# A change to a kernel

A Trainium2 kernel in raw Bass. Each change is traced through the code before it is run; then its result is given, and at the end why.

## The inputs

The reference program's inputs, by name, type and shape:

~~~text
x: float32 [16, 512, 512]
ctx_768: float32 [16, 120, 384]
g_xattn: float32 [1]
g_ffn: float32 [1]
L0_xattn_Wq: float32 [512, 512]
L0_xattn_bq: float32 [512]
L0_xattn_Wk: float32 [384, 512]
L0_xattn_bk: float32 [512]
L0_xattn_Wv: float32 [384, 512]
L0_xattn_bv: float32 [512]
L0_xattn_Wo: float32 [512, 512]
L0_xattn_bo: float32 [512]
L0_ffn_weight_q: int8 [512, 512]
L0_ffn_weight_scale: float32 [512]
L0_ffn_bias: float32 [512]
~~~

## The kernel

This version passes the check below. Parts that the changes do not touch are left out, as marked.

~~~python
from contextlib import ExitStack
import numpy as np
import concourse.bass as bass
from concourse import mybir
ALU = mybir.AluOpType
ACT = mybir.ActivationFunctionType
AX = mybir.AxisListType
F32 = mybir.dt.float32
F32R = mybir.dt.float32r
BF16 = mybir.dt.bfloat16
I8 = mybir.dt.int8
I32 = mybir.dt.int32
P = 128
HEADS = 16
DH = 32
ROWG = P // DH
BANK = 512
# ... lines 18 to 21 left out
def nth(n, per, k=0):
    return n * per + k + 1
def gated_layer(nc, x, x_t, ctx_t, consts_f32, consts_bf16, consts_pick, g_xattn, g_ffn, wq, bq, wk, bk, wv, bv, wo, bo,
                wq8, w_scale, w_bias, out):
    B, S, D = x.shape
    PAIRS, _, CT, KEYS2 = ctx_t.shape
    KEYS = KEYS2 // 2
    QT = S // P
    DT = D // P
    SCALE = float(DH) ** -0.5
    assert S == BANK and D == BANK and QT == 4 and DT == 4 and HEADS == DT * ROWG and B == 2 * PAIRS and B >= 4
    x_v = x.rearrange("b (t p) d -> b t p d", t=QT)
    out_v = out.rearrange("b (t p) d -> b t p d", t=QT)
    rstd_rows = nc.dram_tensor("rstd_rows", (2, S), F32).ap()
    rstd_v = rstd_rows.rearrange("h (p t) -> h p t", t=QT)
    q_rows = nc.dram_tensor("q_rows", (DT, 2, P, S), F32).ap()
    k_rows = nc.dram_tensor("k_rows", (2, 2, DT, P, KEYS2), F32).ap()
    with ExitStack() as ctx:
        def sb(name, shape, dt=F32):
            return ctx.enter_context(nc.sbuf_tensor(name, shape, dt))
        def ps(name, shape, dt=F32):
            return ctx.enter_context(nc.psum_tensor(name, shape, dt))
        def sem(name):
            return ctx.enter_context(nc.semaphore(name))
        ident_r = sb("ident_r", [P, P], F32R)
        ident_b = sb("ident_b", [P, P], BF16)
        ones_f = sb("ones_f", [P, DH])
# ... lines 49 to 61 left out
        rstd_b = sb("rstd_b", [P, S])
        xt = sb("xt", [P, DT, S])
        xt_hi, xt_lo = sb("xt_hi", [P, DT, S], F32R), sb("xt_lo", [P, DT, S], F32R)
        ctx_sb = sb("ctx_sb", [P, CT, KEYS2])
        ctx_hi, ctx_lo = sb("ctx_hi", [P, CT, KEYS2], F32R), sb("ctx_lo", [P, CT, KEYS2], F32R)
        q_sb = [sb(f"q_sb{i}", [P, S]) for i in range(2)]
        q_parts, k_parts = sb("q_parts", [P, 2, S], F32R), sb("k_parts", [P, 2, KEYS2], F32R)
        q_stack = [sb(f"q_stack{i}", [P, ROWG, S], F32R) for i in range(2)]
# ... lines 70 to 74 left out
        probs = sb("probs", [P, ROWG, S])
        inv_sum = sb("inv_sum", [P, S])
        on = sb("on", [P, S])
        with nc.sbuf_tensor("u_tail", [P, CT, D], F32) as u_tail:
            pass
        o_hi0, o_lo0 = sb("o_hi0", [P, DT - 1, S], F32R), sb("o_lo0", [P, DT - 1, S], F32R)
        with nc.sbuf_tensor("wk_stage", [P, CT, D], F32) as wk_stage:
            pass
        o_hi1, o_lo1 = sb("o_hi1", [P, DT - 1, S], F32R), sb("o_lo1", [P, DT - 1, S], F32R)
        o_hi_end, o_lo_end = sb("o_hi_end", [P, S], F32R), sb("o_lo_end", [P, S], F32R)
# ... lines 85 to 96 left out
        pv_ps, sum_ps = ps("pv_ps", [P, BANK]), ps("sum_ps", [P, BANK])
# ... lines 98 to 106 left out
        x_landed = [sem(f"x_landed{t}") for t in range(2)]
        rstd_stored, rstd_landed = sem("rstd_stored"), sem("rstd_landed")
        rstd_spread, rstd0_copied, rstd_copied = sem("rstd_spread"), sem("rstd0_copied"), sem("rstd_copied")
        ident_ready, q0_scaled = sem("ident_ready"), sem("q0_scaled")
        x1st_landed = [sem(f"x1st_landed{t}") for t in range(2, QT)]
        r_landed = [[sem(f"r_landed{i}{t}") for t in range(QT)] for i in range(2)]
        out_stored = [[sem(f"out_stored{i}{t}") for t in range(QT)] for i in range(2)]
        consts_ready, pick_ready, gates_ready = sem("consts_ready"), sem("pick_ready"), sem("gates_ready")
        wq_mean, wq_centred = sem("wq_mean"), sem("wq_centred")
        wq_hi_done, wq_lo_done = sem("wq_hi_done"), sem("wq_lo_done")
        wv_hi_done, wv_lo_done = sem("wv_hi_done"), sem("wv_lo_done")
        wk_hi_done, wk_lo_done = sem("wk_hi_done"), sem("wk_lo_done")
        wo_gated, wo_hi_done, wo_lo_done = sem("wo_gated"), sem("wo_hi_done"), sem("wo_lo_done")
        rows_ready, bias_folded = sem("rows_ready"), sem("bias_folded")
        x_stats, x_mean, x_pool = sem("x_stats"), sem("x_mean"), sem("x_pool")
        x_scaled, xt_hi_done, x_split = sem("x_scaled"), sem("xt_hi_done"), sem("x_split")
        ctx_hi_done, ctx_split = sem("ctx_hi_done"), sem("ctx_split")
        k_done, k_ready = sem("k_done"), sem("k_ready")
        q_done, q_ready = sem("q_done"), sem("q_ready")
        q_hi_done, q0_split, q_split = sem("q_hi_done"), sem("q0_split"), sem("q_split")
        k_hi_done, k0_split, k_split = sem("k_hi_done"), sem("k0_split"), sem("k_split")
        q_stored, q_stacked = [sem(f"q_stored{j}") for j in range(DT)], [sem(f"q_stacked{i}") for i in range(2)]
        k_stored, k_stacked = [sem(f"k_stored{h}") for h in range(2)], [sem(f"k_stacked{h}") for h in range(2)]
        max_spread = sem("max_spread")
        v_done, v_ready = sem("v_done"), sem("v_ready")
        a_done, max_done = sem("a_done"), sem("max_done")
        max_hi_done, max_split = sem("max_hi_done"), sem("max_split")
        max_turned, max_copied = sem("max_turned"), sem("max_copied")
        s_done, p_ready, pv_done = sem("s_done"), sem("p_ready"), sem("pv_done")
        sum_done = sem("sum_done")
        log_done, inv_ready = sem("log_done"), sem("inv_ready")
        o_norm, o_hi_done, o_split = sem("o_norm"), sem("o_hi_done"), sem("o_split")
        xb_ready = sem("xb_ready")
        proj_done, x1_ready = sem("proj_done"), sem("x1_ready")
        x1_stats, x1_mean, x1_pool = sem("x1_stats"), sem("x1_mean"), sem("x1_pool")
        cen_ready, amax_done, q_units, q_steps = (sem(k) for k in ("cen_ready", "amax_done", "q_units", "q_steps"))
        xs_ready = sem("xs_ready")
        scaled, z_ready = sem("scaled"), sem("z_ready")
        z_turned, zt_ready = sem("z_turned"), sem("zt_ready")
        ffn_done, u_ready = sem("ffn_done"), sem("u_ready")
        x1b_ready, out_ready = sem("x1b_ready"), sem("out_ready")
        o_last_split, last_pool, last_steps = sem("o_last_split"), sem("last_pool"), sem("last_steps")
        last_xs = sem("last_xs")
        last_turned, last_zt, last_out = sem("last_turned"), sem("last_zt"), sem("last_out")
        last_stored = sem("last_stored")
        block = ctx.enter_context(nc.Block())
        x0_stage = [x_in[:, 0], x_in[:, 1], on[:], u_sb[:]]
        wq_stage, wv_stage, wo_stage = probs, x1[1][:, 0:CT], x1[0]
        mean_of, rstd0, ident_stage = inv_sum[:, 0:P], inv_sum, rstd_b[:, 0:P]
        w8_stage = u_sb[:].bitcast(I8)
        ADDED_LAST = (1, 2, 3)
        REST = 5
        MAX_HI, MAX_LO = slice(P - 2 * HEADS, P - HEADS), slice(P - HEADS, P)
        STRIPS = [slice(r * DH, (r + 1) * DH) for r in range(ROWG)]
        def is_batch(n):
            return 0 <= n < B
        def k_of(i):
            return i // 2 * 2 + 2
        def keys_of(n):
            return slice((n % 2) * KEYS, (n % 2 + 1) * KEYS)
# ... lines 167 to 170 left out
        def stores_of(n, j):
            return 16 * (n + 1 + (j == DT - 1))
# ... lines 173 to 195 left out
        @block.sync
        def _(sp):
            def load(landed, dst, src):
                sp.dma_start(dst, src).then_inc(landed, 16)
            def rows(w):
                return w.rearrange("(c p) n -> p c n", p=P)
            def load_x(n, t):
                if n == 1 and t >= 2:
                    load(x1st_landed[t - 2], cen[:, t - 2, 0:D], x_v[n, t])
                else:
                    sp.wait_ge(x_stats, nth(0, QT, t) if n == 1 else nth(n, QT, t) - 2)
                    load(x_landed[t % 2], x_in[:, t % 2], x_v[n, t])
            def load_xt(n):
# ... lines 209 to 212 left out
                load(xt_landed, xt[:], x_t[n])
# ... lines 214 to 216 left out
            def load_rstd(n):
                sp.wait_ge(rstd_stored, 16 * (n - 1))
                sp.wait_ge(x_scaled, nth(n - 2, DT, 3))
                load(rstd_landed, rstd_b[:], rstd_rows[n % 2].partition_broadcast(P))
            def load_residual(n, t):
# ... lines 222 to 226 left out
                load(r_landed[n % 2][t], x1_of(n)[:, t], x_v[n, t])
            def load_ctx(pair):
# ... lines 229 to 232 left out
                load(ctx_landed, ctx_sb[:], ctx_t[pair])
            def store_q(n, j):
                sp.wait_ge(*split_of(n, j))
                if n > 0:
                    sp.wait_ge(q_stacked[j % 2], 48 * nth(n - 1, 2, j // 2))
                if n == 0 and j == DT - 1:
                    for part, tile in enumerate(q_parts_of(n, j)):
                        sp.dma_start(q_rows[j, part], tile.bitcast(F32)).then_inc(q_stored[j], 16)
                else:
                    both = q_parts if n > 0 or j == 0 else (o_hi1, o_lo1)[j - 1]
                    sp.dma_start(q_rows[j].rearrange("h p s -> p h s"), both[:, 0:2].bitcast(F32)).then_inc(q_stored[j], 16)
            def stack_q(n, j):
                sp.wait_ge(q_stored[j], stores_of(n, j))
                if n > 0 or j >= 2:
                    sp.wait_ge(s_done, nth(n, DT, j) - 2)
                for block, part in enumerate((0, 1, 0)):
                    load(q_stacked[j % 2], q_stack[j % 2][STRIPS[block]].bitcast(F32),
                         q_rows[j, part].rearrange("(r d) s -> d r s", d=DH))
# ... lines 251 to 259 left out
            def stack_k(n, h):
                sp.wait_ge(k_stored[h], 16 * nth(n // 2, 2, 1))
                if n > 0:
                    sp.wait_ge(s_done, nth(n - 1, DT, 2 * h + 1))
                heads = slice(h * HEADS // 2, (h + 1) * HEADS // 2)
                for block, part in enumerate((0, 0, 1)):
                    rows_of = k_rows[n // 2 % 2, part, 2 * h:2 * h + 2].rearrange("j (r d) k -> d (j r) k", d=DH)
                    load(k_stacked[h], k_stack[STRIPS[block], heads].bitcast(F32), rows_of[:, :, keys_of(n)])
# ... lines 268 to 270 left out
            for c in range(DT):
                load(wq_landed[c], wq_stage[:, c], rows(wq)[:, c])
            load_ctx(0)
            load(wk_landed[0], wk_stage[:, :, 0:D // 2], rows(wk)[:, :, 0:D // 2])
            load(wk_landed[1], wk_stage[:, :, D // 2:D], rows(wk)[:, :, D // 2:D])
            load_xt(0)
            for t in range(QT):
                load(x0_landed[t], x0_stage[t], x_v[0, t])
            load(bk_landed, bk_c[:], bk)
            load(bq_landed, bq_c[:], bq)
            load(gates_landed, gates[:, 0:1], g_xattn.partition_broadcast(P))
            load(gates_landed, gates[:, 1:2], g_ffn.partition_broadcast(P))
            for t in range(QT):
                load_x(1, t)
            load(wv_landed, wv_stage, rows(wv))
            load(wo_landed, wo_stage[:], rows(wo))
            load(bv_landed, bv_c[:], bv)
# ... lines 288 to 291 left out
            store_k(0, 1)
            store_q(0, 0)
            load_x(2, 1)
            stack_k(0, 0)
            stack_q(0, 0)
            store_q(0, 1)
            store_k(0, 2)
            store_k(0, 3)
            load(rest_landed, u_sb[:].bitcast(I32), rows(wq8))
            stack_q(0, 1)
            stack_k(0, 1)
            store_q(0, 2)
            store_q(0, 3)
            load_x(2, 2)
            load_x(2, 3)
            load(rest_landed, gbo_r[:], bo.partition_broadcast(P))
            stack_q(0, 2)
            store_q(1, 0)
            load(rest_landed, gws_r[:], w_scale.partition_broadcast(P))
            load(rest_landed, gbias_r[:], w_bias.partition_broadcast(P))
            load(rest_landed, ident_b[:], consts_bf16)
            load_x(3, 0)
            load_x(3, 1)
            store_rstd(2)
            load_rstd(2)
            load_xt(2)
            def step(i):
                e, b, n, f = i - 2, i + 1, i + 2, i + 3
                if i > 0:
                    stack_q(i, 2)
                if is_batch(e):
                    store(e, 0)
                if i > 0 and is_batch(b):
                    store_q(b, 0)
                if i > 0 and is_batch(f):
                    load_x(f, 2)
                if i > 0:
                    load_residual(i, 0)
                stack_q(i, 3)
                if is_batch(e):
                    store(e, 1)
                if is_batch(b):
                    store_q(b, 1)
                if i == 0:
                    load_x(f, 2)
                if is_batch(f):
                    load_x(f, 3)
                if is_batch(b):
                    stack_k(b, 0)
                if i > 0:
                    load_residual(i, 1)
                if is_batch(b):
                    stack_q(b, 0)
                if is_batch(k_of(i)):
                    store_k(k_of(i) // 2, 2 * (i % 2))
                if is_batch(e):
                    store(e, 2)
                if is_batch(b):
                    store_q(b, 2)
                if is_batch(f + 1):
                    load_x(f + 1, 0)
                if is_batch(b):
                    stack_q(b, 1)
                if is_batch(k_of(i)):
                    store_k(k_of(i) // 2, 2 * (i % 2) + 1)
                if is_batch(e):
                    store(e, 3)
                if is_batch(b):
                    store_q(b, 3)
                    stack_k(b, 1)
                if i == 0:
                    load_residual(i, 0)
                    load_residual(i, 1)
                load_residual(i, 2)
                if is_batch(f):
                    store_rstd(f)
                if is_batch(f + 1):
                    load_x(f + 1, 1)
                load_residual(i, 3)
                if is_batch(n) and n % 2 == 0 and n // 2 + 1 < PAIRS:
                    load_ctx(n // 2 + 1)
                if is_batch(f):
                    load_rstd(f)
                    load_xt(f)
            for i in range(0, B):
                step(i)
            for t in range(QT):
                store(B - 2, t)
            store(LAST, 0)
            for t in range(QT):
# ... lines 382 to 384 left out
        @block.tensor
        def _(pe):
            PASSES = 3
            def three(out_ap, stat, mov, first=True, last=True):
                for p, (a, b) in enumerate(((0, 0), (0, 1), (1, 0))):
# ... lines 390 to 394 left out
            def project_q(n, j, bank, chunks=range(DT)):
                cols = slice(j * P, (j + 1) * P)
# ... lines 397 to 418 left out
            def project_k(pair, j, bank):
                cols, half = slice(j * P, (j + 1) * P), slice(j % 2 * KEYS2, (j % 2 + 1) * KEYS2)
# ... lines 421 to 426 left out
                pe.wait_ge(ctx_split, n // 2 + 1)
                for c in chunks:
                    ins = three(bank[0:KEYS, :], (ctx_hi[:, c, keys_of(n)], ctx_lo[:, c, keys_of(n)]),
                                (wv_hi[:, c], wv_lo[:, c]), c == 0, c == CT - 1)
                    if c == CT - 1:
                        ins.then_inc(v_done, 1)
            def scores_by_query(n, j):
                pe.wait_ge(q_ready, nth(n, DT, j))
                pe.wait_ge(k_ready, nth(n // 2, DT, j))
                for t in range(QT):
                    for r in range(ROWG):
                        ins = pe.matmul(scores[:, r, t * KEYS:(t + 1) * KEYS],
                                        q_of(n, j)[STRIPS[r], t * P:(t + 1) * P],
                                        k_sb[n // 2 % 2][STRIPS[r], j, keys_of(n)], start=True, stop=True)
                ins.then_inc(a_done, 1)
            def turn_max(n, bank):
                pe.wait_ge(max_split, nth(n, 1))
                for t in range(QT):
                    ins = pe.matmul(bank[:, t * P:(t + 1) * P], max_sp[:, t], ident_r[:], start=True, stop=True)
                ins.then_inc(max_turned, 1)
            def scores_by_key(i, j):
                pe.wait_ge(q_stacked[j % 2], 48 * nth(i, 2, j // 2))
                pe.wait_ge(k_stacked[j // 2], 48 * nth(i, 1))
                if j == 1:
                    pe.wait_ge(max_spread, nth(i, 1))
                for r in range(ROWG):
                    if j == 0 and r % 2 == 0:
                        pe.wait_ge(max_copied, nth(i, 2, r // 2))
                    ins = pe.matmul(scores[0:KEYS, r], k_stack[:, j * ROWG + r], q_stack[j % 2][:, r], start=True, stop=True)
                ins.then_inc(s_done, 1)
            def attend(i, j):
                pe.wait_ge(p_ready, nth(i, DT, j))
                if i > 0 or j > 0:
                    pe.wait_ge(o_norm, nth(i, DT, j) - 1)
                for r in range(ROWG):
                    ins = pe.matmul(sum_ps[STRIPS[r], :], ones_f[0:KEYS, :], probs[0:KEYS, r], start=True, stop=True)
                ins.then_inc(sum_done, 1)
                for r in range(ROWG):
                    h = slice((j * ROWG + r) * DH, (j * ROWG + r + 1) * DH)
                    ins = pe.matmul(pv_ps[STRIPS[r], :], v_sb[i % 3][0:KEYS, h], probs[0:KEYS, r], start=True, stop=True)
                ins.then_inc(pv_done, 1)
            def add_heads(m, t, c, bank):
                toks = slice(t * P, (t + 1) * P)
                return three(bank[:], (o_hi[m % 2][c][:, toks], o_lo[m % 2][c][:, toks]), (wo_hi[:, c], wo_lo[:, c]),
                             c == 0, c == DT - 1)
            def project_o(m, t, bank):
                for c in range(DT):
                    ins = add_heads(m, t, c, bank)
                ins.then_inc(proj_done, 1)
            def turn_z(m, h, bank):
                turned = bank[:].bitcast(BF16)
                for t in (2 * h, 2 * h + 1):
                    pe.wait_ge(z_ready, nth(m, QT, t))
                    for c in range(DT):
                        at = (t % 2) * D + c * P
# ... lines 482 to 504 left out
            def spread_rstd(n):
# ... lines 506 to 508 left out
                for t in range(QT):
                    ins = pe.transpose(sum_ps[:, t * P:(t + 1) * P], ln_rstd[:, t:t + 1].broadcast_to([P, P]), ident_r[:].bitcast(F32))
                ins.then_inc(rstd_spread, 1)
            def fold_bias(bank, chunks):
                pe.wait_ge(wo_gated, 1)
                pe.wait_ge(bv_landed, 16)
                for c in chunks:
                    ins = pe.matmul(bank[:], bv_c[:, c:c + 1].broadcast_to([P, P]), wo_stage[:, c],
# ... lines 517 to 519 left out
            def step(i):
# ... lines 521 to 612 left out
                turn_max(b, sum_ps)
# ... lines 614 to 624 left out
            def last_step():
# ... lines 626 to 664 left out
                turn_z(m, 1, sum_ps)
                project_o(i, 3, scores[:, 3])
            def turns_and_layers():
# ... lines 668 to 670 left out
                turn_last(0, pv_ps)
# ... lines 672 to 680 left out
                last_layer(1, sum_ps)
                turn_last(2, pv_ps)
# ... lines 683 to 689 left out
            keep_running(5, pv_ps)
            for c in range(DT):
                pe.wait_ge(wq_landed[c], 16)
                ins = pe.matmul(pv_ps[:], mean_of, wq_stage[:, c], start=c == 0, stop=c == DT - 1)
# ... lines 694 to 717 left out
            turn_max(0, pv_ps)
# ... lines 719 to 728 left out
        @block.scalar
        def _(act):
            def load(landed, dst, src):
                act.dma_start(dst, src).then_inc(landed, 16)
            def high_x(n, c):
# ... lines 734 to 738 left out
                act.activation(xt_hi[:, c], xt[:, c], ACT.Copy).then_inc(xt_hi_done, 1)
            def high_wq(c):
                act.wait_ge(wq_centred, c + 1)
                act.activation(wq_hi[:, c], wq_stage[:, c], ACT.Copy).then_inc(wq_hi_done, 1)
            def high_ctx(pair):
                act.wait_ge(ctx_landed, 16 * (pair + 1))
                if pair > 0:
                    act.wait_ge(v_done, nth(2 * pair - 1, 1))
                act.activation(flat(ctx_hi), flat(ctx_sb), ACT.Copy).then_inc(ctx_hi_done, 1)
            def bias_k(pair, j, bank):
                half = 0 if pair == 0 else j % 2
                act.wait_ge(k_done, nth(pair, DT, j if pair == 0 else j // 2 * 2 + 1))
                act.activation(k_sb[pair % 2][:, j], bank[:, half * KEYS2:(half + 1) * KEYS2], ACT.Identity,
                               bias=bk_c[:, j:j + 1]).then_inc(k_ready, 1)
            def bias_q(n, j, bank):
                act.wait_ge(*split_of(n - (j < 2), (j + 2) % DT))
                act.wait_ge(q_done, nth(n, DT, j))
                act.activation(q_of(n, j), bank[:], ACT.Identity, bias=bq_c[:, j:j + 1]).then_inc(q_ready, 1)
            def bias_q0(j):
                act.wait_ge(q0_scaled, j + 1)
                act.activation(q_of(0, j), q_of(0, j), ACT.Identity, bias=bq_c[:, j:j + 1]).then_inc(q_ready, 1)
            def split_high(n, j):
                act.wait_ge(q_ready, nth(n, DT, j))
                if n == 0 and j == 1:
                    act.wait_ge(wk_lo_done, CT)
                if n == 1 and j == 0:
                    act.wait_ge(q_stored[0], stores_of(0, 0))
                elif n > 0:
                    act.wait_ge(q_stored[(j - 1) % DT], stores_of(n - (j == 0), (j - 1) % DT))
                act.activation(q_parts_of(n, j)[0], q_of(n, j), ACT.Copy).then_inc(q_hi_done, 1)
            def split_high_k(pair, j):
                act.wait_ge(k_ready, nth(pair, DT, j))
                if pair > 0:
                    act.wait_ge(k_stored[(j - 1) // 2 % 2], 16 * (2 * pair + (j > 0) * (1 + (j == 2))))
                act.activation(k_parts_of(pair, j)[:, 0], k_sb[pair % 2][:, j], ACT.Copy).then_inc(k_hi_done, 1)
            def copy_v(n, bank):
                act.wait_ge(v_done, nth(n, 1))
                act.activation(v_sb[n % 3][0:KEYS], bank[0:KEYS], ACT.Copy).then_inc(v_ready, 1)
            def high_max(n):
                act.wait_ge(max_done, nth(n, DT, 3))
                act.activation(max_sp[:, :, MAX_HI], row_max[:].rearrange("p (t r) j -> p t (r j)", r=ROWG),
                               ACT.Copy).then_inc(max_hi_done, 1)
            def copy_max(n, bank):
                act.wait_ge(max_turned, nth(n, 1))
                for two in (slice(0, 2), slice(2, 4)):
                    act.activation(q_stack[0][STRIPS[3], two], bank[STRIPS[3]].unsqueeze(1).broadcast_to([DH, 2, S]),
                                   ACT.Copy).then_inc(max_copied, 1)
            def spread_max(n):
                act.wait_ge(max_copied, nth(n, 2, 1))
                act.activation(q_stack[1][STRIPS[3]], q_stack[0][STRIPS[3]], ACT.Copy).then_inc(max_spread, 1)
            def exponentials(i, j):
                act.wait_ge(s_done, nth(i, DT, j))
                if i > 0 or j > 0:
                    act.wait_ge(pv_done, nth(i, DT, j) - 1)
                act.activation(probs[0:KEYS], scores[0:KEYS], ACT.Exp, scale=SCALE).then_inc(p_ready, 1)
            def log_sums(i, j):
                act.wait_ge(sum_done, nth(i, DT, j))
                if i > 0 or j > 0:
                    act.wait_ge(o_norm, nth(i, DT, j) - 1)
                act.activation(inv_sum[:], sum_ps[:], ACT.Ln).then_inc(log_done, 1)
            def invert_sums(i, j):
                act.wait_ge(log_done, nth(i, DT, j))
                act.activation(inv_sum[:], inv_sum[:], ACT.Exp, scale=-1.0).then_inc(inv_ready, 1)
            def high_o(i, j):
                if j == DT - 1 and i > 0:
                    act.wait_ge(proj_done, nth(i - 1, QT, QT - 1))
                act.wait_ge(o_norm, nth(i, DT, j))
                if i > 1:
                    act.wait_ge(proj_done, nth(i - 2, QT, 3))
                act.activation(o_hi[i % 2][j], on[:], ACT.Copy).then_inc(o_hi_done, 1)
            def centre(m, t):
                act.wait_ge(x1_mean, nth(m, QT, t))
                if m > 0 or t >= 2:
                    act.wait_ge(z_ready, nth(m, QT, t) - 2)
                act.activation(cen[:, t % 2, 0:D], x1_of(m)[:, t], ACT.Identity, scale=-1.0,
                               bias=x1_mv[:, t, 0:1]).then_inc(cen_ready, 1)
            def quant_round(m, t):
# ... lines 816 to 818 left out
            def integers(m, t):
# ... lines 820 to 822 left out
                act.activation(z_b[t % 2][:], cen[:, t % 2, 0:D], ACT.Copy, bias=-MAGIC).then_inc(z_ready, 1)
# ... lines 824 to 830 left out
                               bias=magic[:]).then_inc(scaled, 1)
            def integers_last(t):
                act.wait_ge(scaled, nth(LAST, QT, t))
                act.activation(z_last[t], cen_last[t], ACT.Copy, bias=-MAGIC).then_inc(z_ready, 1)
            def copy_zt_own(m, h, bank):
                act.wait_ge(z_turned, nth(m, 2, h))
                act.activation(zt_own, bank[:].bitcast(BF16), ACT.Copy).then_inc(zt_ready, 1)
            def copy_zt_last(t, bank):
                act.wait_ge(last_turned, t + 1)
                act.activation(zt_last[t], bank[:].bitcast(BF16)[:, 0:D], ACT.Copy).then_inc(last_zt, 1)
            def copy_zt(m, h, bank):
                act.wait_ge(z_turned, nth(m, 2, h))
                if m > 0 or h > 0:
                    act.wait_ge(ffn_done, nth(m, QT, 2 * h) - 1)
                act.activation(zt[:].rearrange("p t c s -> p (t c s)"), bank[:].bitcast(BF16), ACT.Copy).then_inc(zt_ready, 1)
            def step(i):
                e, m, b, n = i - 2, i - 1, i + 1, i + 2
                keys_next = is_batch(n) and n % 2 == 0
                values_next = is_batch(n) and n % 2 == 1
                pair = n // 2
                exponentials(i, 0)
                if is_batch(e):
                    centre(e, 3)
                if is_batch(b):
                    bias_q(b, 0, bank_b)
                if is_batch(b):
                    split_high(b, 0)
                log_sums(i, 0)
                invert_sums(i, 0)
                spread_max(i)
                if is_batch(e):
                    quant_round(e, 2)
                    quant_round(e, 3)
                if keys_next:
                    bias_k(pair, 0, bank_b)
                    bias_k(pair, 1, bank_b)
                if values_next and i > 1:
                    copy_v(n - 1, bank_b)
                high_o(i, 0)
                if is_batch(e):
                    integers(e, 2)
                    integers(e, 3)
                exponentials(i, 1)
                if is_batch(m):
                    centre(m, 0)
                if is_batch(b):
                    bias_q(b, 1, bank_b)
                if i == 0:
                    act.wait_ge(wo_gated, 1)
                    act.activation(flat(wo_hi), flat(wo_stage), ACT.Copy).then_inc(wo_hi_done, 1)
                if is_batch(e):
                    copy_zt(e, 1, bank_a)
                if is_batch(b):
                    split_high(b, 1)
                log_sums(i, 1)
                invert_sums(i, 1)
                if i == 0:
                    copy_v(2, bank_a)
                if is_batch(k_of(i)):
                    split_high_k(k_of(i) // 2, 2 * (i % 2))
                high_o(i, 1)
                exponentials(i, 2)
                if is_batch(m):
                    centre(m, 1)
                if is_batch(b):
                    bias_q(b, 2, bank_a)
                    split_high(b, 2)
                log_sums(i, 2)
                invert_sums(i, 2)
                if is_batch(m):
                    quant_round(m, 0)
                    quant_round(m, 1)
                if i == 0:
                    bias_k(pair, 2, bank_a)
                    bias_k(pair, 3, bank_a)
                high_o(i, 2)
                if is_batch(k_of(i)):
                    split_high_k(k_of(i) // 2, 2 * (i % 2) + 1)
                if is_batch(m):
                    integers(m, 0)
                    integers(m, 1)
                exponentials(i, 3)
                if is_batch(m):
                    centre(m, 2)
                if is_batch(b):
                    bias_q(b, 3, bank_b)
                if is_batch(m):
                    copy_zt(m, 0, bank_a)
                if is_batch(b):
                    split_high(b, 3)
                if is_batch(n):
                    high_x(n, 0)
                log_sums(i, 3)
                invert_sums(i, 3)
                if is_batch(n):
                    high_x(n, 1)
                if is_batch(b):
                    high_max(b)
                if is_batch(n):
                    high_x(n, 2)
                    high_x(n, 3)
                if is_batch(b):
                    copy_max(b, sum_ps)
                high_o(i, 3)
                if keys_next and i > 0:
                    bias_k(pair, 2, bank_a)
                    bias_k(pair, 3, bank_a)
                if values_next:
                    copy_v(n, bank_a)
                    if is_batch(n + 1):
                        high_ctx(pair + 1)
            def last_step():
                i, m, e = LAST, LAST - 1, LAST - 2
                exponentials(i, 0)
                spread_max(i)
                centre(e, 3)
                log_sums(i, 0)
                invert_sums(i, 0)
                exponentials(i, 1)
                quant_round(e, 2)
                quant_round(e, 3)
                high_o(i, 0)
                integers(e, 2)
                integers(e, 3)
                centre(m, 0)
                log_sums(i, 1)
                invert_sums(i, 1)
                exponentials(i, 2)
                copy_zt(e, 1, bank_b)
                centre(m, 1)
                high_o(i, 1)
                quant_round(m, 0)
                quant_round(m, 1)
                log_sums(i, 2)
                invert_sums(i, 2)
                exponentials(i, 3)
                high_o(i, 2)
                integers(m, 0)
                integers(m, 1)
                log_sums(i, 3)
                invert_sums(i, 3)
                centre(m, 2)
                high_o(i, 3)
                copy_zt(m, 0, bank_b)
                centre(m, 3)
                quant_round(m, 2)
# ... lines 977 to 979 left out
            def turns_and_layers():
# ... lines 981 to 984 left out
                copy_zt_own(LAST - 1, 1, sum_ps)
# ... lines 986 to 988 left out
                copy_zt_last(0, pv_ps)
# ... lines 990 to 995 left out
                copy_zt_last(2, pv_ps)
                copy_zt_last(3, scores[:, 0])
                for k, t in enumerate(ADDED_LAST):
                    act.wait_ge(last_out, k + 1)
                    act.dma_start(out_v[LAST, t], x1_of(LAST)[:, t]).then_inc(last_stored, 16)
            load(ident_landed, ident_stage, consts_f32)
            load(picks_landed, picks[:], consts_pick)
            act.preload_act_table_set("natural_log_exp_and_others")
            act.wait_ge(ident_landed, 16)
            act.activation(ident_r[:], ident_stage, ACT.Copy).then_inc(ident_ready, 1)
# ... lines 1006 to 1013 left out
            for c in range(CT):
                act.activation(wk_hi[:, c], wk_stage[:, c], ACT.Copy).then_inc(wk_hi_done, 1)
            act.wait_ge(rstd_spread, 1)
            act.activation(rstd0[:], sum_ps[:], ACT.Copy).then_inc(rstd0_copied, 1)
# ... lines 1018 to 1024 left out
            act.activation(wv_hi[:, 0], wv_stage[:, 0], ACT.Copy).then_inc(wv_hi_done, 1)
            bias_q0(1)
            split_high(0, 0)
            for c in range(1, CT):
                act.activation(wv_hi[:, c], wv_stage[:, c], ACT.Copy).then_inc(wv_hi_done, 1)
# ... lines 1030 to 1038 left out
            act.activation(rstd_b[:].rearrange("q (p t) -> q t p", t=QT), sum_ps[:].rearrange("q (t p) -> q t p", t=QT),
                           ACT.Copy).then_inc(rstd_copied, 1)
# ... lines 1041 to 1044 left out
            copy_max(0, pv_ps)
# ... lines 1046 to 1053 left out
        @block.vector
        def _(dve):
# ... lines 1056 to 1074 left out
            def centre_wq(c):
                dve.wait_ge(wq_mean, 1)
                dve.tensor_tensor(wq_stage[:, c], wq_stage[:, c], pv_ps[:], ALU.subtract).then_inc(wq_centred, 1)
            def gate_rows():
                dve.wait_ge(rest_landed, 16 * REST)
                dve.tensor_scalar(gws_r[:], gws_r[:], gates[:, 1:2], -1.0 / Q_MAX, ALU.mult, ALU.mult)
                dve.tensor_scalar(gbias_r[:], gbias_r[:], gates[:, 1:2], None, ALU.mult)
            def fold_rows(bank):
                dve.wait_ge(bv_ready, 1)
                dve.scalar_tensor_tensor(out=gbo_r[:], in0=gbo_r[:], scalar=gates[:, 0:1], in1=bank[:], op0=ALU.mult,
                                         op1=ALU.add).then_inc(bias_folded, 1)
            def low_x(n, c):
                dve.wait_ge(xt_hi_done, nth(n, DT, c))
                dve.tensor_tensor(xt_lo[:, c], xt[:, c], xt_hi[:, c].bitcast(F32), ALU.subtract).then_inc(x_split, 1)
            def low_ctx(pair):
                dve.wait_ge(ctx_hi_done, pair + 1)
                dve.tensor_tensor(flat(ctx_lo), flat(ctx_sb), flat(ctx_hi).bitcast(F32), ALU.subtract).then_inc(ctx_split, 1)
            def maxima(n, j):
                if j == 0 and n > 0:
                    dve.wait_ge(max_split, nth(n - 1, 1))
                dve.wait_ge(a_done, nth(n, DT, j))
                dve.tensor_reduce(row_max[:].rearrange("p (t r) j -> p r t j", r=ROWG)[:, :, :, j],
                                  scores[:, :, 0:QT * KEYS].rearrange("p r (t k) -> p r t k", t=QT),
                                  AX.X, ALU.max).then_inc(max_done, 1)
            def low_max(n):
                dve.wait_ge(max_hi_done, nth(n, 1))
                dve.tensor_tensor(max_sp[:, :, MAX_LO], row_max[:].rearrange("p (t r) j -> p t (r j)", r=ROWG),
                                  max_sp[:, :, MAX_HI].bitcast(F32), ALU.subtract).then_inc(max_split, 1)
            def split_low(n, j):
                dve.wait_ge(q_hi_done, nth(n, DT, j))
                dve.tensor_tensor(q_parts[:, 1], q_of(n, j), q_parts[:, 0].bitcast(F32), ALU.subtract).then_inc(q_split, 1)
            def split_low_k(pair, j):
                dve.wait_ge(k_hi_done, nth(pair, DT, j))
                parts = k_parts_of(pair, j)
                dve.tensor_tensor(parts[:, 1], k_sb[pair % 2][:, j], parts[:, 0].bitcast(F32),
                                  ALU.subtract).then_inc(k_split, 1)
            def normalise_o(i, j):
                dve.wait_ge(inv_ready, nth(i, DT, j))
                dve.wait_ge(pv_done, nth(i, DT, j))
                if i > 0 or j > 0:
                    dve.wait_ge(o_split, nth(i, DT, j) - 1)
                dve.tensor_tensor(on[:], pv_ps[:], inv_sum[:], ALU.mult).then_inc(o_norm, 1)
            def residual(m, t, bank):
                dve.wait_ge(proj_done, nth(m, QT, t))
                dve.wait_ge(xb_ready, nth(m, QT, t))
                dve.tensor_tensor(x1_of(m)[:, t], bank[:], x1_of(m)[:, t], ALU.add).then_inc(x1_ready, 1)
            def x1_statistics(m, t):
                dve.wait_ge(x1_ready, nth(m, QT, t))
                dve.bn_stats(x1_stat[:, t], x1_of(m)[:, t]).then_inc(x1_stats, 1)
                dve.wait_ge(x1_stats, nth(m, QT, t))
                dve.bn_aggr(x1_mv[:, t], x1_stat[:, t]).then_inc(x1_mean, 1)
            def quant_max(m, t):
                dve.wait_ge(cen_ready, nth(m, QT, t))
                dve.wait_ge(x1_pool, nth(m, 8, 4 * (t // 2) + 3))
                dve.tensor_reduce(q_amax[:, t:t + 1], cen[:, t % 2], AX.X, ALU.max,
                                  apply_absolute_value=True).then_inc(amax_done, 1)
            def quant_factors(m, h):
                two = slice(2 * h, 2 * h + 2)
# ... lines 1133 to 1137 left out
                dve.reciprocal(q_rec[:, two], q_unit[:, two]).then_inc(q_steps, 1)
# ... lines 1139 to 1146 left out
            def quant_factors_last(t):
                one = slice(t, t + 1)
# ... lines 1149 to 1175 left out
            def step(i):
# ... lines 1177 to 1225 left out
                    maxima(b, 2)
                normalise_o(i, 2)
                if is_batch(e):
                    dequantise(e, 3, bank_b)
                if i == 0:
                    x_statistics(3, 2)
                    gate_rows()
                if is_batch(m):
                    residual(m, 2, bank_a)
                if is_batch(m):
                    x1_statistics(m, 2)
                if is_batch(f):
                    x_statistics(f, 3)
                if is_batch(k_of(i)):
                    split_low_k(k_of(i) // 2, 2 * (i % 2) + 1)
                if is_batch(b):
                    split_low(b, 3)
                    maxima(b, 3)
                if is_batch(m):
                    dequantise(m, 0, bank_a)
                if is_batch(b):
                    low_max(b)
                normalise_o(i, 3)
                if i == 0:
                    fold_rows(bank_b)
                if is_batch(n):
                    low_x(n, 0)
                if is_batch(m):
                    residual(m, 3, bank_b)
                if is_batch(n):
                    low_x(n, 1)
                    low_x(n, 2)
                    low_x(n, 3)
                if is_batch(m):
                    x1_statistics(m, 3)
                if i == LAST - 1:
                    dequantise(m, 1, bank_a)
                if i == 0:
                    dve.tensor_copy(flat(w8_b), w8_stage).then_inc(rows_ready, 1)
                    dve.wait_ge(rows_ready, 1)
            def last_step():
                i, m, e = LAST, LAST - 1, LAST - 2
                quant_max(e, 2)
                quant_max(e, 3)
                quant_factors(e, 1)
                normalise_o(i, 0)
                residual(m, 0, bank_b)
                x1_statistics(m, 0)
                residual(m, 1, bank_a)
                x1_statistics(m, 1)
                normalise_o(i, 1)
                quant_max(m, 0)
                dequantise(e, 2, bank_b)
                quant_max(m, 1)
# ... lines 1280 to 1291 left out
            def turns_and_layers():
# ... lines 1293 to 1314 left out
                dequantise_own(LAST, 1, sum_ps)
# ... lines 1316 to 1323 left out
            dve.memset(max_sp[:].bitcast(F32), 0.0).then_inc(consts_ready, 1)
            dve.memset(magic[:], MAGIC).then_inc(consts_ready, 1)
            dve.wait_ge(picks_landed, 16)
            dve.tensor_scalar(k_stack[STRIPS[3]], picks[STRIPS[3]].unsqueeze(2).broadcast_to([DH, HEADS, KEYS]), -1.0, None,
                              ALU.mult).then_inc(pick_ready, 1)
            for c in range(DT):
                centre_wq(c)
            for t in range(QT):
                x_statistics(0, t)
            for c in range(DT):
                low_x(0, c)
            x_statistics(1, 0)
            scale_q0(0, bank_a)
            x_statistics(1, 1)
            scale_q0(1, bank_b)
            low_ctx(0)
            maxima(0, 0)
            x_statistics(1, 2)
            scale_q0(2, bank_a)
            maxima(0, 1)
            x_statistics(1, 3)
            scale_q0(3, bank_b)
            maxima(0, 2)
            split_low_k(0, 2)
            split_low_k(0, 3)
            maxima(0, 3)
            low_max(0)
            low_x(1, 0)
            low_x(1, 1)
            low_x(1, 2)
            low_x(1, 3)
            low_ctx(1)
            x_statistics(2, 0)
            x_statistics(2, 1)
            dve.wait_ge(gates_ready, 1)
            dve.wait_ge(wo_landed, 16)
            dve.tensor_scalar(flat(wo_stage), flat(wo_stage), gates[:, 0:1], None, ALU.mult).then_inc(wo_gated, 1)
            for i in range(0, LAST):
                step(i)
            last_step()
            turns_and_layers()
        @block.gpsimd
        def _(pool):
            def x_rstds(n):
                pool.wait_ge(x_mean, nth(n, QT, 3))
                if n > 2:
                    pool.wait_ge(rstd_stored, 16 * (n - 2))
                elif n > 0:
                    pool.wait_ge(rstd_spread, n)
                pool.tensor_scalar(ln_var[:], ln_mv[:, :, 1], LN_EPS, 1.0, ALU.add, ALU.mult).then_inc(x_pool, 1)
                pool.wait_ge(x_pool, nth(n, 2, 0))
                pool.tensor_tensor(ln_rstd[:], ln_var[:], half_neg[:], ALU.pow).then_inc(x_pool, 1)
            def scale_x(n, c):
                if n > 1:
                    pool.wait_ge(rstd_landed, 16 * (n - 1))
                else:
# ... lines 1380 to 1392 left out
            def x1_deviations(m, h):
                two = slice(2 * h, 2 * h + 2)
                pool.wait_ge(x1_mean, nth(m, QT, 2 * h + 1))
                pool.tensor_scalar(x1_var[:, two], x1_mv[:, two, 1], LN_EPS, 1.0, ALU.add, ALU.mult).then_inc(x1_pool, 1)
                pool.wait_ge(x1_pool, nth(m, 8, 4 * h))
                pool.tensor_tensor(x1_rstd[:, two], x1_var[:, two], half_neg[:, two], ALU.pow).then_inc(x1_pool, 1)
                pool.wait_ge(x1_pool, nth(m, 8, 4 * h + 1))
                pool.tensor_tensor(x1_std[:, two], x1_var[:, two], x1_rstd[:, two], ALU.mult).then_inc(x1_pool, 1)
# ... lines 1401 to 1403 left out
                pool.tensor_scalar(cen[:, :, D], x1_std[:, two], Q_EPS, 1.0, ALU.mult, ALU.mult).then_inc(x1_pool, 1)
            def deviation_last(t):
                one = slice(t, t + 1)
# ... lines 1407 to 1410 left out
            def quant_units(m, h):
                two = slice(2 * h, 2 * h + 2)
                pool.wait_ge(amax_done, nth(m, QT, 2 * h + 1))
                pool.tensor_tensor(q_xs[:, two], q_amax[:, two], x1_rstd[:, two], ALU.mult).then_inc(xs_ready, 1)
# ... lines 1415 to 1434 left out
            def step(i):
# ... lines 1436 to 1440 left out
                if i == 0:
                    x_rstds(2)
                    low_wo(slice(0, 1))
# ... lines 1444 to 1446 left out
                if i == 0:
                    low_wo(slice(1, DT))
# ... lines 1449 to 1547 left out
def kernel(x, ctx_768, g_xattn, g_ffn, L0_xattn_Wq, L0_xattn_bq, L0_xattn_Wk, L0_xattn_bk, L0_xattn_Wv, L0_xattn_bv,
# ... lines 1549 to 1555 left out
    B, KEYS, DC = ctx_768.shape
    DT = x.shape[2] // P
# ... lines 1558 to 1575 left out
~~~

## The check

Each version is built for the chip and then run in the instruction-level simulator with its race detector on. The run must end, and the outputs must be finite and agree with the reference within bounds. A version can fail by a data race, a semaphore race, a deadlock, NaN or inf, wrong values, a read of memory that it has not written, or a refusal by the build. The simulator fills memory that was never written with NaN and refuses most reads of bytes that still belong to an earlier tile. The race detector takes semaphore waits and drains, with what follows from them, as order. Queue order serves between TensorE's matmuls and transposes, except in the row-tile case below; on another engine it does not order a compute instruction's write after an earlier compute instruction's read, whatever the distance. It also counts as data races, when nothing orders them, two engines on one PSUM bank and 32-partition quadrant, reads included; two matmuls from different row tiles of one tiling mode into one bank and quadrant; and two Pool instructions in which different Q7 cores both read or both write the same 16 partitions, the cores being counted from each operand's start partition. A wait on an engine's compute instruction covers its earlier compute instructions. Most reads of SBUF or PSUM bytes last written under another tensor's name are refused, padding included.

## Change 1, to the kernel above

~~~diff
--- before.py
+++ after.py
@@ -131,7 +131,7 @@
         v_done, v_ready = sem("v_done"), sem("v_ready")
         a_done, max_done = sem("a_done"), sem("max_done")
         max_hi_done, max_split = sem("max_hi_done"), sem("max_split")
-        max_turned, max_copied = sem("max_turned"), sem("max_copied")
+        max_turned, max_copied, max_ended = sem("max_turned"), sem("max_copied"), sem("max_ended")
         s_done, p_ready, pv_done = sem("s_done"), sem("p_ready"), sem("pv_done")
         sum_done = sem("sum_done")
         log_done, inv_ready = sem("log_done"), sem("inv_ready")
@@ -451,7 +451,7 @@
                     pe.wait_ge(max_spread, nth(i, 1))
                 for r in range(ROWG):
                     if j == 0 and r % 2 == 0:
-                        pe.wait_ge(max_copied, nth(i, 2, r // 2))
+                        pe.wait_ge((max_copied, max_ended)[r // 2], nth(i, 1))
                     ins = pe.matmul(scores[0:KEYS, r], k_stack[:, j * ROWG + r], q_stack[j % 2][:, r], start=True, stop=True)
                 ins.then_inc(s_done, 1)
             def attend(i, j):
@@ -780,11 +780,11 @@
                                ACT.Copy).then_inc(max_hi_done, 1)
             def copy_max(n, bank):
                 act.wait_ge(max_turned, nth(n, 1))
-                for two in (slice(0, 2), slice(2, 4)):
-                    act.activation(q_stack[0][STRIPS[3], two], bank[STRIPS[3]].unsqueeze(1).broadcast_to([DH, 2, S]),
-                                   ACT.Copy).then_inc(max_copied, 1)
+                act.activation(q_stack[0][STRIPS[3], 0:2], bank[STRIPS[3]].unsqueeze(1).broadcast_to([DH, 2, S]),
+                               ACT.Copy).then_inc(max_copied, 1)
             def spread_max(n):
-                act.wait_ge(max_copied, nth(n, 2, 1))
+                act.wait_ge(max_copied, nth(n, 1))
+                act.wait_ge(max_ended, nth(n, 1))
                 act.activation(q_stack[1][STRIPS[3]], q_stack[0][STRIPS[3]], ACT.Copy).then_inc(max_spread, 1)
             def exponentials(i, j):
                 act.wait_ge(s_done, nth(i, DT, j))
@@ -1100,6 +1100,11 @@
                 dve.wait_ge(max_hi_done, nth(n, 1))
                 dve.tensor_tensor(max_sp[:, :, MAX_LO], row_max[:].rearrange("p (t r) j -> p t (r j)", r=ROWG),
                                   max_sp[:, :, MAX_HI].bitcast(F32), ALU.subtract).then_inc(max_split, 1)
+            def end_max(n, bank):
+                dve.wait_ge(max_turned, nth(n, 1))
+                if n > 0:
+                    dve.wait_ge(s_done, nth(n - 1, DT, 2))
+                dve.tensor_copy(q_stack[0][STRIPS[3], 2:4], bank[STRIPS[3]].unsqueeze(1).broadcast_to([DH, 2, S])).then_inc(max_ended, 1)
             def split_low(n, j):
                 dve.wait_ge(q_hi_done, nth(n, DT, j))
                 dve.tensor_tensor(q_parts[:, 1], q_of(n, j), q_parts[:, 0].bitcast(F32), ALU.subtract).then_inc(q_split, 1)
@@ -1250,6 +1255,8 @@
                     fold_rows(bank_b)
                 if is_batch(n):
                     low_x(n, 0)
+                if is_batch(b):
+                    end_max(b, sum_ps)
                 if is_batch(m):
                     residual(m, 3, bank_b)
                 if is_batch(n):
@@ -1349,6 +1356,7 @@
             maxima(0, 3)
             low_max(0)
             low_x(1, 0)
+            end_max(0, pv_ps)
             low_x(1, 1)
             low_x(1, 2)
             low_x(1, 3)
~~~

### Trace

1. Hunks in order.
 - Semaphores: `max_ended` is added beside `max_turned` and `max_copied`.
 - `scores_by_key`, j = 0: the waits at r = 0 and r = 2 become `(max_copied, max_ended)[r // 2]` at `nth(i, 1)`.
 - `copy_max` (ScalarE): the loop over two halves becomes one copy into `q_stack[0][STRIPS[3], 0:2]`, with one increment per batch.
 - `spread_max` (ScalarE): waits `max_copied` and `max_ended`, each at `nth(n, 1)`.
 - New `end_max` (VectorE): reads `bank[STRIPS[3]]`, writes `q_stack[0][STRIPS[3], 2:4]`, increments `max_ended`.
 - VectorE `step`: `end_max(b, sum_ps)` after `low_x(n, 0)`.
 - VectorE prologue: `end_max(0, pv_ps)` after `low_x(1, 0)`.

2. Semaphore counts. `nth(n, per, k=0)` is n * per + k + 1, so `nth(i, 1)` is i + 1. `copy_max` now increments `max_copied` once per batch: 1 after batch 0, 2 after batch 1, B after batch B - 1. `end_max` does the same for `max_ended`: once in the prologue for batch 0, then once in step i for b = i + 1, with i from 0 to LAST - 1. For i = 0, r = 0 waits `max_copied` >= 1 and r = 2 waits `max_ended` >= 1; for i = 3 both wait 4. Each semaphore has one incrementing engine. Is any old two-per-batch wait left in print? The only printed uses are in `scores_by_key` and `spread_max`, and both were altered. Counts agree.

3. Operands of `end_max`. The source is fp32 PSUM, partitions 96 to 127, read by VectorE, one tensor input. The destination is SBUF F32R, shape [32, 2, 512], and the source `unsqueeze(1).broadcast_to([DH, 2, S])` has the same shape. VectorE may read PSUM and write SBUF, and the ScalarE form used the same shapes. The start partition 96 is quadrant aligned. Nothing here is illegal on its face.

4. Write-after-read on `q_stack[0]` slots 2:4 of strip 3. Previous readers are the matmuls of batch n - 1 with j = 0 and j = 2, and `spread_max(n - 1)`. The line `dve.wait_ge(s_done, nth(n - 1, DT, 2))` for n = 1 is 0 * 4 + 2 + 1 = 3, the increment of j = 2. TensorE matmuls complete in order, so j = 0 is covered. `spread_max(n - 1)` increments `max_spread`, which j = 1 waits for before its own `s_done`, so that read is covered too. Stacking DMAs write `STRIPS[0]` to `STRIPS[2]`, never strip 3. This access closes.

5. Reads after the write. TensorE at r = 2 waits `max_ended`, and program order carries that to r = 3. r = 0 and 1 read slots 0:2, which `max_copied` covers. For j = 2 the same slots were awaited earlier on the same queue. `spread_max` reads all four slots after both waits. No reader takes unwritten bytes.

6. Reuse of the bank afterwards. In the step case the bank is `sum_ps`. The next writer of `sum_ps` in the printed lines is `attend(i, 0)` of the next step, which waits `p_ready`; that follows `exponentials`, which waits `s_done` at j = 0, and that followed both semaphores. So the next matmul write comes after both reads. The left-out TensorE lines after `turn_max` cannot be checked for other uses.

7. Deadlock question: can `end_max(b)` stall VectorE on something that itself needs later VectorE work? `max_turned` needs `turn_max`, which waits `max_split`; `low_max(b)` is earlier on the VectorE queue. `s_done` of batch i at j = 2 precedes `normalise_o(i, 3)`, also earlier on the queue, through `pv_done`. The TensorE lines around `turn_max` are left out, so whether residual work stands between is not decidable, but the printed lines show no cycle.

8. The two reads of one bank. After the change ScalarE executes `act.activation(q_stack[0][STRIPS[3], 0:2], bank[STRIPS[3]]...)` after `max_turned`, and VectorE executes `dve.tensor_copy(..., bank[STRIPS[3]]...)` after the same `max_turned`. Both read the same bank and partitions 96 to 127. The Trainium skill's PSUM page says that two different engines on one bank and 32-partition quadrant collide, reads against reads included, with disturbed data. Does anything order the pair?

9. Step i = 0, b = 1, n = 2. VectorE order: `low_max(1)`, `normalise_o(0, 3)`, `fold_rows`, `low_x(2, 0)`, `end_max(1, sum_ps)`. ScalarE order: `high_x(2, 0)`, `log_sums(0, 3)`, `invert_sums(0, 3)`, `high_x(2, 1)`, `high_max(1)`, `high_x(2, 2)`, `high_x(2, 3)`, `copy_max(1, sum_ps)`, `high_o(0, 3)`.
 VectorE's ScalarE-side waits up to `end_max` are `max_hi_done`, `inv_ready` and `xt_hi_done` at nth(2, 4, 0) = 9, all met by ScalarE instructions ahead of `copy_max`. `end_max` itself waits `max_turned` >= 2 and `s_done` >= 3, both TensorE increments. None follows `copy_max(1)`.
 In the other direction, `copy_max` waits only `max_turned`, and ScalarE waits for `max_ended`, the increment on `end_max`'s read, in `spread_max(1)`, after `copy_max`. The pair is unordered.

10. Could the prologue pair be ordered? `end_max(0, pv_ps)` follows `low_x(1, 0)`, which waits `xt_hi_done` >= 5. Where ScalarE issues `high_x(1, 0)` relative to `copy_max(0, pv_ps)` is in left-out lines; if it comes after, the two reads are ordered there. Either way step 9 stands on printed lines, and it repeats for every b from 1 to LAST. For a late step with no batch n, `low_x` is skipped and even less separates the two.

11. Weighing. Counts, operands, reuse of `q_stack` and the next matmul all close. What remains is ScalarE and VectorE reading `sum_ps`, quadrant 3, both released by the one `max_turned` increment, with no wait between them. The missing order holds on every schedule, so the race detector is expected to report a PSUM bank conflict, in step 0 at the latest. Values would have been right apart from that collision.

Verdict before the run: it fails with a data race (chance of passing: 4 in 100).

### Result

The version failed with a data race.

~~~text
PsumBankConflict: PSUM bank conflict (core 0): Activation READ(pv_ps) and the earlier DVE READ(pv_ps) both use PSUM bank 4, partitions 96-127, and nothing orders them: the earlier instruction is DVE instruction #44 and engine Activation is only synchronized with DVE instructions through #42.
Prior Instruction I-8984 : DVE TensorCopy wait:S[max_turned]>=1 out=[dt.float32r@q_stack0_set+197632:[[2048, 32], [1, 1024]]] in=[dt.float32@pv_ps_set+49152:[[512, 32], [0, 2], [1, 512]]]  update:S[max_ended]++1
Current Instruction I-6748 : ACT Activation wait:S[max_turned]>=1 out=[dt.float32r@q_stack0_set+196608:[[2048, 32], [1, 1024]]] in=[dt.float32@pv_ps_set+49152:[[512, 32], [0, 2], [1, 512]], 0, 1, 0] func=ActivationFunctionType.Copy  update:S[max_copied]++1
~~~

## Trying a fix

Step 9 found this fault, and the run shows its prologue form from step 10: `copy_max(0, pv_ps)` and `end_max(0, pv_ps)`, DVE #44, read bank 4, partitions 96-127. Activation is synchronized only through DVE #42. `end_max` must wait for `max_copied` of its own batch.

~~~diff
--- before.py
+++ after.py
@@ -1103,4 +1103,5 @@
             def end_max(n, bank):
                 dve.wait_ge(max_turned, nth(n, 1))
+                dve.wait_ge(max_copied, nth(n, 1))
                 if n > 0:
                     dve.wait_ge(s_done, nth(n - 1, DT, 2))
~~~

`max_copied` reaches n + 1 when the ScalarE read ends, so the VectorE read of the same bank follows it in the prologue and in every step. The new risk is a deadlock if ScalarE, ahead of `copy_max`, needs VectorE work behind `end_max`. In the prologue the message's #42 excludes that; in the steps the printed order shows no such need, though left-out TensorE and Pool lines keep some doubt. Chance of passing: 87 in 100.

The patched version passed the check.

The run confirms that one wait in `end_max` orders the pair in the prologue and in every step, with no deadlock; the patched version was not run on a chip. It cures the fault and keeps the half copy on VectorE. It gives up the overlap of the two bank reads, and with it the `max_turned` wait above is implied. The forecast's doubt about the steps rested on left-out lines, and the pass settles it.

## Why change 1 failed

The deciding rule is the check's: two engines on one PSUM bank and 32-partition quadrant must be ordered, reads included. The Trainium skill's PSUM page states it for the chip as well. Before the change ScalarE alone read the turned maxima from the bank, for both halves, so there was no second reader to order with it.

A chip can be harmed where the two reads overlap in time: that page measured ScalarE-read with VectorE-read collisions raising `PSUM_COLLISION`, with mostly wrong data read. This kernel on a chip: not run.

The trace in hindsight. The forecast was right, and steps 8 and 9 decided it.

Step 9's list of waits leaves out `bv_ready` in `fold_rows` and `o_split` in `normalise_o`, whose producers are not printed, so it has a small gap; later batches do not run `fold_rows`, but they do wait on `o_split`.

Step 10 left the prologue open because of left-out lines; the message settles it as unordered, and the fault is met there first. Step 11's "Values would have been right apart from that collision" was a guess then; the patched version, with the reads ordered, passed the check on values. The unordered `sum_ps` pair of step 9 was not reached by the failing run; the patched version runs that pair ordered.

To carry over. When half of a PSUM read is moved to a second engine, check that a wait, or a chain of waits, orders the two reads where they share a bank and 32-partition quadrant, even though both only read; a shared start semaphore releases them together.
